# A change to a kernel

A Trainium2 kernel in raw Bass. Each change is traced through the code before it is run; then its result is given, and at the end why.

## The inputs

The reference program's inputs, by name, type and shape:

~~~text
x: float32 [4, 1024, 256]
ctx_1024: float32 [4, 154, 256]
fside_BxSxS2_0: float32 [4, 1024, 154]
L0_attn_cons_vec: float32 [16]
L0_attn_Wq: float32 [256, 256]
L0_attn_bq: float32 [256]
L0_attn_Wk: float32 [256, 256]
L0_attn_bk: float32 [256]
L0_attn_Wv: float32 [256, 256]
L0_attn_bv: float32 [256]
L0_attn_cg_W: float32 [256, 16]
L0_attn_cg_b: float32 [16]
L0_attn_am_W: float32 [16, 16]
L0_attn_am_b: float32 [16]
L0_attn_ca_Win: float32 [256, 768]
L0_attn_ca_bin: float32 [768]
L0_attn_ca_Wout: float32 [256, 256]
L0_attn_ca_bout: float32 [256]
L0_attn_mc_Win: float32 [256, 768]
L0_attn_mc_bin: float32 [768]
L0_attn_mc_Wout: float32 [256, 256]
L0_attn_mc_bout: float32 [256]
L0_attn_Wo: float32 [256, 256]
L0_attn_bo: float32 [256]
L0_xattn_Wq: float32 [256, 256]
L0_xattn_bq: float32 [256]
L0_xattn_Wk: float32 [256, 256]
L0_xattn_bk: float32 [256]
L0_xattn_Wv: float32 [256, 256]
L0_xattn_bv: float32 [256]
L0_xattn_Wo: float32 [256, 256]
L0_xattn_bo: float32 [256]
L0_xattn_distance_scaling: float32 []
L0_ffn_gate_w: float32 [256, 8]
L0_ffn_w_gate: float32 [8, 256, 512]
L0_ffn_w_up: float32 [8, 256, 512]
L0_ffn_w_down: float32 [8, 512, 256]
L0_ffn_ws_gate: float32 [256, 512]
L0_ffn_ws_up: float32 [256, 512]
L0_ffn_ws_down: float32 [512, 256]
~~~

## The kernel

This version passes the check below. Parts that the changes do not touch are left out, as marked.

~~~python
from contextlib import ExitStack
import concourse.bass as bass
from concourse import mybir
F32 = mybir.dt.float32
FR = mybir.dt.float32r
U32 = mybir.dt.uint32
ALU = mybir.AluOpType
ACT = mybir.ActivationFunctionType
AX = mybir.AxisListType
P = 128
B = 4
S = 1024
# ... lines 13 to 15 left out
CH = 512
NT = CH // P
CPB = S // CH
NCH = TOK // CH
NH = 16
HD = H // NH
GH = 4
NG = NH // GH
AH = 32
BH = 4
BHD = H // BH
KC = S // P
# ... lines 28 to 31 left out
EP = 96
LOWEST = -3e38
NE = 8
# ... lines 35 to 37 left out
def mm3(pe, out, la, lb, ra, rb):
    steps = [(x, y) for k in range(len(la)) for x, y in ((la[k], ra[k]), (la[k], rb[k]), (lb[k], ra[k]))]
    for n, (x, y) in enumerate(steps):
        last = pe.matmul(out, x, y, start=(n == 0), stop=(n == len(steps) - 1))
# ... lines 42 to 48 left out
class Kit:
    def __init__(self, nc, stack, name):
        self.nc, self.stack, self.name = nc, stack, name
    def sb(self, name, shape, dt=F32):
        return self.stack.enter_context(self.nc.sbuf_tensor(f"{self.name}_{name}", shape, dt))
    def ps(self, name, shape, dt=F32):
        return self.stack.enter_context(self.nc.psum_tensor(f"{self.name}_{name}", shape, dt))
    def sem(self, name):
        return self.stack.enter_context(self.nc.semaphore(f"{self.name}_{name}"))
# ... lines 58 to 72 left out
def input_projections(nc, A, scr, ident):
    with ExitStack() as stack:
# ... lines 75 to 120 left out
        def _(sp):
            for src, col in ((A["L0_attn_Wq"], Q0), (A["L0_attn_Wk"], K0), (A["L0_attn_Wv"], V0)):
                sp.dma_start(raw[:, :, col:col + H], src.rearrange("(k p) n -> p k n", p=P)).then_inc(w_in, 16)
# ... lines 124 to 133 left out
            sp.dma_start(amr[0:HD, :], A["L0_attn_am_W"]).then_inc(am_in, 16)
            sp.dma_start(amr[HD:HD + 1, :], A["L0_attn_am_b"].rearrange("(o n) -> o n", o=1)).then_inc(am_in, 16)
            sp.dma_start(amr[HD + 1:HD + 2, :], A["L0_attn_cg_b"].rearrange("(o n) -> o n", o=1)).then_inc(am_in, 16)
            sp.wait_ge(cons_set, 1)
            sp.dma_start(cons[0:HD, :], A["L0_attn_cons_vec"].rearrange("(p o) -> p o", o=1), allow_slow_non_contiguous=True).then_inc(cons_in, 16)
# ... lines 139 to 142 left out
            with sp.Fori(0, B) as b:
                for hf in range(CPB):
                    i = 2 * b + hf
                    for s in range(NS):
                        sp.wait_ge(b_done, 4 + NS * i + s + 1)
                        dst, j = dest[s]
                        sp.dma_start(dst[:, bass.ds(b * H + j * P, P), hf * CH:(hf + 1) * CH]
                                     .rearrange("a p n -> p a n"), ab[:, s % 4]).then_inc(part_out[s % 4], 16)
                    for tt in range(NT):
                        sp.wait_ge(ev_dve, 2 + ND * i + ND - NT + tt + 1)
                        tok = hf * CH + tt * P
                        sp.dma_start(v_v[bass.ds(b, 1), tok:tok + P].rearrange("o p g c -> p (o g) c"),
                                     v16[:, hf, tt].rearrange("p (g h) c -> p g (h c)", g=NG)).then_inc(v_out[hf], 16)
                    sp.dma_start(scr["cv"][bass.ds(b * S + hf * CH, CH)].rearrange("(t p) c -> p t c", p=P), v64[:, hf])\
# ... lines 157 to 162 left out
        def _(pool):
# ... lines 164 to 166 left out
            pool.memset(v16[:, :, :, :, HD:HD + 1], 1.0).then_inc(v_set, 1)
            pool.sem_inc(b_done, 4)
            with pool.Fori(0, B) as b:
# ... lines 170 to 175 left out
        def _(pe):
            pe.wait_ge(cons_in, 16)
            pe.wait_ge(am_done, 1)
            for j in range(KH):
                last = pe.matmul(psg[:, j:j + 1], am[:, j * P:(j + 1) * P], cons[:], start=True, stop=True)
            last.then_inc(g_ps, 1)
            def turn(i):
                pe.wait_ge(x_in, 16 * i + 16)
                pe.wait_ge(xb_done, i + 1)
                for kh in range(KH):
                    for tt in range(NT):
                        last = pe.transpose(psx[:, kh, tt * P:(tt + 1) * P], xt[:, tt, kh * P:(kh + 1) * P], ident[:])
                last.then_inc(xT_ps, 1)
            def chunk(i, hf, more):
                pe.wait_ge(xb_done, i + 2)
                la, lb = halves(xa[:, hf]), halves(xb[:, hf])
                for n in range(NB):
# ... lines 193 to 201 left out
                    if kinds[n] == "v":
                        tok = slice((n - NB + NT) * P, (n - NB + NT + 1) * P)
                        mm3(pe, pso[:, n % 2], [x[:, tok] for x in la], [x[:, tok] for x in lb],
                            halves(wa, slice(V0, V0 + 2 * H)), halves(wb, slice(V0, V0 + 2 * H))).then_inc(mm_done, 1)
                    else:
                        w = slice(wcol[n], wcol[n] + P)
# ... lines 208 to 210 left out
            with pe.Fori(0, B - 1) as b:
# ... lines 212 to 216 left out
        def _(act):
            def load(i):
                act.dma_start(xt[:], x_v[bass.ds(i, 1)].rearrange("o p t h -> p (o t) h")).then_inc(x_in, 16)
            def take(i, slot, more):
                act.wait_ge(xT_ps, i + 1)
                act.activation(xa[:, slot], psx[:], ACT.Copy).then_inc(xa_done, 1)
                if more:
                    load(i + 1)
            def chunk(i, hf, ahead):
                for n in range(NB):
                    if n == TURN and ahead:
                        take(i + 1, 1 - hf, ahead > 1)
# ... lines 229 to 239 left out
            load(0)
# ... lines 241 to 243 left out
            with act.Fori(0, B - 1) as b:
# ... lines 245 to 249 left out
        def _(dve):
# ... lines 251 to 253 left out
            for kh in range(KH):
                dve.tensor_copy(raw[:, kh, G0:G0 + H].rearrange("p (h d) -> p h d", h=NH),
                                cg[:, kh].unsqueeze(2).broadcast_to([P, NH, HD])).then_inc(cg_done, 1)
            dve.wait_ge(am_in, 48)
            dve.tensor_copy(am[:].rearrange("p (h d) -> p h d", h=NH),
                            amr[:].unsqueeze(2).broadcast_to([HD + 2, NH, HD])).then_inc(am_done, 1)
# ... lines 260 to 269 left out
                dve.tensor_tensor(xb[:, slot], psx[:], xa[:, slot].bitcast(F32), ALU.subtract).then_inc(xb_done, 1)
            take(0, 0)
            def chunk(b, hf, more):
                i = CPB * b + hf
                for n in range(NB):
                    if n == TURN and more:
                        take(i + 1, 1 - hf)
                    if kinds[n] == "mod":
                        continue
                    if kinds[n] == "q":
                        s, j = split.index(n), n // 2
                        dve.wait_ge(mm_done, NB * i + n + 1)
                        dve.wait_ge(ev_act, NA * i + nth[n - 1] + 1)
                        dve.wait_ge(b_done, NS * i + s + 1)
                        dve.scalar_tensor_tensor(out=t[:, s % 4], in0=pso[:, n % 2], scalar=bias[:, 0, j:j + 1],
                                                 in1=mod[:, j], op0=ALU.add, op1=ALU.mult).then_inc(ev_dve, 1)
                        dve.wait_ge(ev_dve, 2 + ND * i + nth[n] + 1)
                    if kinds[n] == "lin":
                        s = split.index(n)
                        dve.wait_ge(ev_act, NA * i + nth[n] + 1)
                    if kinds[n] != "v":
                        dve.wait_ge(part_out[s % 4], 16 * (NS // 4 * i + s // 4 + 1))
                        dve.tensor_copy(ab[:, s % 4, 0].bitcast(FR), t[:, s % 4]).then_inc(a_done, 1)
                        continue
                    tt = n - NB + NT
                    dve.wait_ge(mm_done, NB * i + n + 1)
                    if tt == 0:
                        dve.wait_ge(v_out[hf], VS * b + VS)
                    dve.tensor_tensor(v16[:, hf, tt, :, 0:HD], pso[:, n % 2, 0:H].rearrange("p (h d) -> p h d", h=NH),
                                      vbias[:, 0:H].rearrange("p (h d) -> p h d", h=NH), ALU.add)
                    dve.tensor_tensor(v64[:, hf, tt], pso[:, n % 2, H:2 * H], vbias[:, H:2 * H], ALU.add).then_inc(ev_dve, 1)
            with dve.Fori(0, B - 1) as b:
                for hf in range(CPB):
                    chunk(b, hf, True)
            for hf in range(CPB):
                chunk(B - 1, hf, hf == 0)
# ... lines 306 to 325 stand in the diff
        mrow_in = [[k.sem(f"mrow_in{n}{h}") for h in range(CPB)] for n in range(NG)]
        m_out = [k.sem(f"m_out{h}") for h in range(CPB)]
# ... lines 328 to 351 stand in the diff
                sp.wait_ge(m_ready, CPB * G + hq + 1)
                turned = scr["m"][hq].rearrange("(c b r) -> b c r", b=4, r=32)
# ... lines 354 to 507 stand in the diff
        HP = 2
        NP = BH // HP
        NSTEP = CPB * KC
        MROW = P - 1
        RING = 4
        ADD0 = RING
        ONES = 32
        PV0 = NSTEP * (NP - 1) + RING
        MAX_LOADS, LOADS = 4, 3
        qs, ks = k.sb("qs", [P, NP, 2, HP, S], FR), k.sb("ks", [P, NP, 2, HP, S], FR)
        vs = k.sb("vs", [P, NP, KC, HP * BHD])
        ones = k.sb("ones", [P, ONES])
        probs = k.sb("probs", [P, RING, HP, CH])
        sums = k.sb("sums", [P, CPB, HP, CH])
        ev, evd = k.sb("ev", [P, CPB, CH]), k.sb("evd", [HP * ONES, CPB, CH])
        m1 = k.sb("m1", [P, CPB, HP * NT])
        mneg, mturn = k.sb("mneg", [P, 32]), k.sb("mturn", [P, 32])
        mrows = k.sb("mrows", [P, CPB, 32], FR)
        pst = k.ps("pst", [P, HP, CH])
        psm = k.ps("psm", [P, 2, 2, CH])
        pacc = k.ps("pacc", [P, CH])
        pden = k.ps("pden", [P, CH])
        filled_q, filled_k, mneg_set = k.sem("filled_q"), k.sem("filled_k"), k.sem("mneg_set")
        loaded_max = [k.sem(f"loaded_max{n}") for n in range(NP)]
        loaded = [k.sem(f"loaded{n}") for n in range(NP)]
        mrow_in = [[k.sem(f"mrow_in{n}{h}") for h in range(CPB)] for n in range(NP)]
        m_out = [k.sem(f"m_out{h}") for h in range(CPB)]
        ev_out = [k.sem(f"ev_out{h}") for h in range(CPB)]
        ones_set = k.sem("ones_set")
        mx_ready, mx_done, m_chain, m_ready, row_moved = (
            k.sem(n) for n in ("mx_ready", "mx_done", "m_chain", "m_ready", "row_moved"))
        st_ready, exp_done, pv_done, acc_out, den_ready, den_out = (
            k.sem(n) for n in ("st_ready", "exp_done", "pv_done", "acc_out", "den_ready", "den_out"))
        sum_done = [k.sem(f"sum_done{j}") for j in range(HP)]
        mx_list = [(hq, j, i) for hq in range(CPB) for j in range(HP) for i in range(NT)]
        NM = len(mx_list)
        HALF = NM // CPB
        FROM = 6
        upto = [0 if s < FROM else 2 * -(-(s - FROM + 1) * NM // (NSTEP - FROM)) for s in range(NSTEP)]
        block = stack.enter_context(nc.Block())
        def adds_before(G, s):
            x = s - RING
            x += x % KC == 0
            return ADD0 + (KC - 1) * (CPB * G + x // KC) + x % KC
        @block.sync
        def _(sp):
            def load(G, slot):
                sp.wait_ge(pv_done, PV0 + NSTEP * (G - NP + 1))
                for dst, src_, n, r, part in ((qs, "q", 0, 0, 0), (ks, "k", 0, 0, 0), (qs, "q", 0, 1, 0), (ks, "k", 0, 1, 1),
                                              (qs, "q", 1, 0, 1), (ks, "k", 1, 0, 0)):
                    sp.dma_start(dst[r * BHD:(r + 1) * BHD, slot, n].bitcast(F32),
                                 src[src_][part, bass.ds(G * P, P)].rearrange("(j d) n -> d j n", j=HP))\
                        .then_inc(loaded[slot] if n else loaded_max[slot], 16)
            def load_v(b, slot):
                sp.dma_start(vs[:, slot], src["v"][bass.ds(b * S, S), slot * P:(slot + 1) * P]
                             .rearrange("(c p) n -> p c n", p=P)).then_inc(loaded[slot], 16)
            def max_row(G, slot, uses, hq):
                sp.wait_ge(m_ready, CPB * G + hq + 1)
                turned = src["m"][hq].rearrange("(c b r) -> b c r", b=4, r=32)
                for q in range(4):
                    sp.dma_start(turned[q], mrows[32 * q:32 * q + HP * NT, hq].bitcast(F32)).then_inc(m_out[hq], 16)
                sp.wait_ge(m_out[hq], 64 * G + 64)
                sp.dma_start(qs[MROW:P, slot, 1, :, hq * CH:(hq + 1) * CH].bitcast(F32),
                             src["m"][hq:hq + 1].rearrange("o (j n) -> o j n", j=HP)).then_inc(mrow_in[slot][hq], 16)
                sp.wait_ge(mrow_in[slot][hq], 16 * uses + 16)
                sp.sem_inc(row_moved, 1)
            def store(G, qh):
                sp.wait_ge(acc_out, CPB * G + qh + 2)
                sp.wait_ge(den_out, CPB * G + qh + 2)
                sp.dma_start(src["out"][bass.ds(G * P, P), qh * CH:(qh + 1) * CH], ev[:, qh]).then_inc(ev_out[qh], 16)
                for j in range(HP):
                    sp.dma_start(src["den"][bass.ds(G * HP + j, 1), qh * CH:(qh + 1) * CH],
                                 evd[j * ONES:j * ONES + 1, qh]).then_inc(ev_out[qh], 16)
            def group(b, g, ahead):
                G = b * NP + g
                store(G, 0)
                if ahead >= 1:
                    max_row(G + 1, (g + 1) % NP, b + (g + 1) // NP, 0)
                if ahead >= 2:
                    load(G + NP, g)
                    load_v(b + 1, g)
                store(G, 1)
                if ahead >= 1:
                    max_row(G + 1, (g + 1) % NP, b + (g + 1) // NP, 1)
            for qh in range(CPB):
                sp.sem_inc(ev_out[qh], 48)
            for slot in range(NP):
                load(slot, slot)
                load_v(0, slot)
            for hq in range(CPB):
                max_row(0, 0, 0, hq)
            with sp.Fori(0, B - 1) as b:
                for g in range(NP):
                    group(b, g, 2)
            for g in range(NP):
                group(B - 1, g, NP - 1 - g)
            for qh in range(CPB):
                sp.wait_ge(ev_out[qh], 48 + 48 * B * NP)
        def add_up(eng, j, G, s):
            qh, kc = divmod(s, KC)
            if kc == 0:
                return
            eng.wait_ge(exp_done, 2 + HP * (NSTEP * G + s) + j + 1)
            adds = (KC - 1) * (CPB * G + qh)
            if kc == 1:
                eng.wait_ge(den_ready, CPB * G + qh + 1)
                before = probs[:, (s - 1) % RING, j]
            else:
                eng.wait_ge(sum_done[j], ADD0 + adds + kc - 1)
                before = sums[:, qh, j]
            eng.tensor_tensor(sums[:, qh, j], before, probs[:, s % RING, j], ALU.add).then_inc(sum_done[j], 1)
        @block.gpsimd
        def _(pool):
            for slot in range(NP):
                pool.memset(qs[BHD:P, slot, 1].bitcast(F32), 0.0).then_inc(filled_q, 1)
            pool.sem_inc(sum_done[1], ADD0)
            pool.wait_ge(filled_q, NP)
            with pool.Fori(0, B) as b:
# ... lines 626 to 629 left out
        def _(pe):
            def maxima(G, slot, uses, lo, hi):
                for u in range(lo, hi):
                    n, kh = divmod(u, 2)
                    hq, j, i = mx_list[n]
                    if u == 0:
                        pe.wait_ge(filled_q, slot + 1)
                        pe.wait_ge(filled_k, slot + 1)
                        pe.wait_ge(loaded_max[slot], 16 * MAX_LOADS * uses + 16 * MAX_LOADS)
                    if kh == 0:
                        pe.wait_ge(mx_done, NM * G + n + 1)
                    q0 = (hq * NT + i) * P
                    last = pe.matmul(psm[:, n % 2, kh], qs[:, slot, 0, j, q0:q0 + P], ks[:, slot, 0, j, kh * CH:(kh + 1) * CH],
                                     start=True, stop=True)
                    if kh == 1:
                        last.then_inc(mx_ready, 1)
            def values(G, slot, s):
                qh, kc = divmod(s, KC)
                pe.wait_ge(exp_done, 2 + HP * (NSTEP * G + s + 1))
                if kc == 0:
                    pe.wait_ge(acc_out, CPB * G + qh + 1)
                for j in range(HP):
                    last = pe.matmul(pacc[j * BHD:(j + 1) * BHD], vs[:, slot, kc, j * BHD:(j + 1) * BHD], probs[:, s % RING, j],
                                     start=(kc == 0), stop=(kc == KC - 1))
                last.then_inc(pv_done, 1)
            def row_sums(G, qh):
                for j in range(HP):
                    pe.wait_ge(sum_done[j], ADD0 + (KC - 1) * (CPB * G + qh + 1))
                pe.wait_ge(den_out, CPB * G + qh + 1)
                for j in range(HP):
                    last = pe.matmul(pden[j * ONES:(j + 1) * ONES], ones[:], sums[:, qh, j], start=True, stop=True)
                last.then_inc(den_ready, 1)
            def group(b, g, more):
                G = b * NP + g
                nxt = (G + 1, (g + 1) % NP, b + (g + 1) // NP)
                pe.wait_ge(loaded[g], 16 * LOADS * b + 16 * LOADS)
                for s in range(NSTEP):
                    qh, kc = divmod(s, KC)
                    if kc == 0:
                        pe.wait_ge(mrow_in[g][qh], 16 * b + 16)
                    lo, hi = (upto[s - 1] if s else 0), upto[s]
                    for j in range(HP):
                        pe.wait_ge(exp_done, HP * (NSTEP * G + s) + j + 1)
                        for n in range(2):
                            last = pe.matmul(pst[:, j], ks[:, g, n, j, kc * P:(kc + 1) * P],
                                             qs[:, g, n, j, qh * CH:(qh + 1) * CH], start=(n == 0), stop=(n == 1))
                        last.then_inc(st_ready, 1)
                        if more:
                            mid = (lo + hi) // 2
                            maxima(*nxt, *((lo, mid) if j == 0 else (mid, hi)))
                        if s > 0 and j == 1:
                            values(G, g, s - 1)
                    if s == KC + 2:
                        row_sums(G, 0)
                values(G, g, NSTEP - 1)
                row_sums(G, 1)
            pe.sem_inc(pv_done, PV0)
# ... lines 687 to 695 left out
        def _(act):
            def copy_out(G, qh):
                act.wait_ge(pv_done, PV0 + NSTEP * G + KC * (qh + 1))
                act.wait_ge(ev_out[qh], 48 * G + 48)
                act.activation(ev[:, qh], pacc[:], ACT.Copy).then_inc(acc_out, 1)
            act.sem_inc(exp_done, 2)
            act.sem_inc(acc_out, 1)
            with act.Fori(0, B) as b:
                for g in range(NP):
                    G = b * NP + g
                    for s in range(NSTEP):
                        qh, kc = divmod(s, KC)
                        for j in range(HP):
                            act.wait_ge(st_ready, HP * (NSTEP * G + s) + j + 1)
                            if j == 0:
                                act.wait_ge(pv_done, PV0 + NSTEP * G + s - RING + 1)
                            act.wait_ge(sum_done[j], adds_before(G, s))
                            act.activation(probs[:, s % RING, j], pst[:, j], ACT.Exp, scale=BHD ** -0.5).then_inc(exp_done, 1)
# ... lines 714 to 717 left out
        def _(dve):
            def maxima(G, lo, hi):
                for n in range(lo // 2, hi // 2):
                    hq, j, i = mx_list[n]
                    dve.wait_ge(mx_ready, NM * G + n + 1)
                    col = j * NT + i
                    dve.tensor_reduce(m1[:, hq, col:col + 1], psm[:, n % 2], AX.XY, ALU.max).then_inc(mx_done, 1)
                    if n % HALF == HALF - 1:
                        finish(G, hq)
            def finish(G, hq):
                dve.wait_ge(mx_done, 2 + NM * G + (hq + 1) * HALF)
                dve.tensor_scalar(mneg[:, 0:HP * NT], m1[:, hq], -1.0, None, ALU.mult).then_inc(m_chain, 1)
                dve.wait_ge(m_chain, 2 * (CPB * G + hq) + 1)
                dve.transpose(mturn[:], mneg[:]).then_inc(m_chain, 1)
                dve.wait_ge(m_chain, 2 * (CPB * G + hq) + 2)
                if not (isinstance(G, int) and G == 0):
                    dve.wait_ge(row_moved, CPB * (G - 1) + hq + 1)
                dve.tensor_copy(mrows[:, hq], mturn[:]).then_inc(m_ready, 1)
            def copy_out(G, qh):
                dve.wait_ge(den_ready, 2 + CPB * G + qh + 1)
                dve.wait_ge(ev_out[qh], 48 * G + 48)
                dve.tensor_copy(evd[:, qh], pden[0:HP * ONES]).then_inc(den_out, 1)
            def group(b, g, more):
                G = b * NP + g
                for s in range(NSTEP):
                    add_up(dve, 0, G, s)
                    if s == KC + 3:
                        copy_out(G, 0)
                    if more:
                        maxima(G + 1, upto[s - 1] if s else 0, upto[s])
                copy_out(G, 1)
# ... lines 749 to 771 left out
def join_attention(nc, A, scr):
    with ExitStack() as stack:
# ... lines 774 to 815 left out
        def _(sp):
# ... lines 817 to 830 left out
            def load(b, hf):
                sp.wait_ge(pb_done, NSP * b + NSP)
                cols = slice(hf * CH, (hf + 1) * CH)
                for c in range(KH):
                    sp.dma_start(r16[:, hf, c], craw_v[bass.ds(b * NH + c * NH // KH, NH // KH), 0:HD, cols]).then_inc(raw_in[hf], 16)
                sp.dma_start(c64[:, hf], scr["cout"][bass.ds(b * H, H), cols].rearrange("(c p) n -> p c n", p=P))\
                    .then_inc(raw_in[hf], 16)
# ... lines 838 to 847 left out
            def store_projected(b, hf):
                i = 2 * b + hf
                for s in range(4):
                    sp.wait_ge(b_done, 4 + 4 * i + s + 1)
                    dst, j = dest[s]
# ... lines 853 to 996 left out
        def _(dve):
# ... lines 998 to 1017 left out
            def spread_sums(b):
                for hf in range(CPB):
                    dve.wait_ge(raw_in[hf], 16 * RAWS * (b + 1))
                for m, (hf, n) in enumerate(spread):
                    if m == NSP // 2:
                        for x in range(2 * KH):
                            dve.wait_ge(cna_done, 2 * KH * b + x + 1)
                            at = (slice(None), x // KH, x % KH)
# ... lines 1026 to 1063 left out
def project_and_norm(nc, A, scr, ident, cross, keep=None):
    with ExitStack() as stack:
# ... lines 1066 to 1112 left out
        def _(sp):
# ... lines 1114 to 1130 left out
            def load(b, hf):
                sp.wait_ge(pb_done, 4 * b + 4)
                cols = slice(hf * CH, (hf + 1) * CH)
                if cross:
                    for c in range(KH):
                        sp.dma_start(c64[:, hf, c], craw_v[bass.ds(b * NH + c * NH // KH, NH // KH), 0:HD, cols])\
                            .then_inc(raw_in[hf], 16)
                else:
                    sp.dma_start(c64[:, hf], scr["cout"][bass.ds(b * H, H), cols].rearrange("(c p) n -> p c n", p=P))\
                        .then_inc(raw_in[hf], 16)
# ... lines 1141 to 1235 left out
        def _(pe):
# ... lines 1237 to 1267 left out
            def turn(b, hf):
# ... lines 1269 to 1272 left out
                for kh in range(KH):
                    for tt in range(NT):
                        last = pe.transpose(turned[hf][:, kh, tt * P:(tt + 1) * P], x1[:, hf, tt, kh * P:(kh + 1) * P], ident[:])
# ... lines 1276 to 1305 left out
        def _(act):
# ... lines 1307 to 1330 left out
            def turn(b, hf):
                act.wait_ge(xT_ready, 2 * b + hf + 1)
                dst = keep[0][:, :, bass.ds(b * S + hf * CH, CH)] if cross else xa[:, hf]
# ... lines 1334 to 1469 left out
def context_projections(nc, A, scr, ident, dist, distT):
    with ExitStack() as stack:
        k = Kit(nc, stack, "cx")
        NE_ = 2 * B
        HB = NE_ // 2
# ... lines 1475 to 1495 left out
        def _(sp):
# ... lines 1497 to 1504 left out
            for s, (j, u) in enumerate(k_units):
                sp.wait_ge(b_done, s + 1)
                for part in range(2):
                    for n in range(2):
                        row = (2 * u + n) * H + j * P
# ... lines 1510 to 1529 left out
        def _(pe):
            pe.wait_ge(ctx_in, 16)
            for n, (kh, u) in enumerate(x_units):
                if n >= 2:
                    pe.wait_ge(xb_done, n - 1)
                for e in range(HB):
                    last = pe.transpose(px[:, n % 2, e, 0:E2], ctx[:, HB * u + e, kh * P:(kh + 1) * P], ident[0:E2, 0:E2])
# ... lines 1537 to 1552 left out
            for n, (b, e, hq) in enumerate(d_units):
# ... lines 1554 to 1556 left out
                for i in range(NT):
                    last = pe.transpose(pd[0:E2, n % 2, i], dist[:, b, hq * NT + i, e * E2:(e + 1) * E2], ident[:])
# ... lines 1559 to 1613 left out
def attend_cross(nc, scr, dist, distT):
    with ExitStack() as stack:
        k = Kit(nc, stack, "ac")
        ONE, LAST = 4 * HD, 6 * HD
        MROW = LAST - 1
        NSTEP = CPB * 2
        qs, ks = k.sb("qs", [LAST, NG, GH, S], FR), k.sb("ks", [LAST, NG, GH, 2, EP], FR)
        vs = k.sb("vs", [EP, NG, 2, GH * AH])
        probs = k.sb("probs", [EP, 2, GH, CH])
        ev = k.sb("ev", [P, CPB, CH])
        bias = k.sb("bias", [P, S // P, S2])
        m1 = k.sb("m1", [P, CPB, GH * NT])
        mneg, mturn = k.sb("mneg", [P, 32]), k.sb("mturn", [P, 32])
        mrows = k.sb("mrows", [P, CPB, 32], FR)
        pst = k.ps("pst", [P, 2, 2, CH])
        psm = k.ps("psm", [P, 2, 2, 2, P])
        pacc = k.ps("pacc", [P, CPB, CH])
        filled_q, filled_k, zeroed, mneg_set, bias_done, mx_seen = (
            k.sem(n) for n in ("filled_q", "filled_k", "zeroed", "mneg_set", "bias_done", "mx_seen"))
        loaded = [k.sem(f"loaded{n}") for n in range(NG)]
        mrow_in = [[k.sem(f"mrow_in{n}{h}") for h in range(CPB)] for n in range(NG)]
        m_out = [k.sem(f"m_out{h}") for h in range(CPB)]
        ev_out = [k.sem(f"ev_out{h}") for h in range(CPB)]
        mx_ready, mx_done, m_chain, m_ready, row_moved = (
            k.sem(n) for n in ("mx_ready", "mx_done", "m_chain", "m_ready", "row_moved"))
        st_ready, add_done, exp_done, pv_done, acc_out = (
            k.sem(n) for n in ("st_ready", "add_done", "exp_done", "pv_done", "acc_out"))
        LOADS = 9
        PV0 = NSTEP * (NG - 1) + 2
        mx_list = [(hq, jp, i) for hq in range(CPB) for jp in range(GH // 2) for i in range(NT)]
        NM = len(mx_list)
        PER = NM // NSTEP
# ... lines 1646 to 1648 left out
            def load(G, slot):
                sp.wait_ge(pv_done, PV0 + NSTEP * (G - NG + 1))
                for r, (qp, kp) in enumerate(((0, 0), (0, 1), (1, 0), (1, 1))):
                    sp.dma_start(qs[r * HD:(r + 1) * HD, slot].bitcast(F32),
                                 scr["xq"][qp, bass.ds(G * GH * HD, GH * HD)].rearrange("(j d) n -> d j n", j=GH))\
                        .then_inc(loaded[slot], 16)
                    sp.dma_start(ks[r * HD:(r + 1) * HD, slot].rearrange("p j e n -> p j (e n)").bitcast(F32),
                                 scr["xk"][kp, bass.ds(G * GH * HD, GH * HD)].rearrange("(j d) n -> d j n", j=GH))\
                        .then_inc(loaded[slot], 16)
                sp.dma_start(vs[:, slot], scr["xv"][bass.ds(G * 2 * EP, 2 * EP)].rearrange("(e p) n -> p e n", p=EP))\
                    .then_inc(loaded[slot], 16)
            def max_row(G, slot, uses, hq):
                sp.wait_ge(m_ready, CPB * G + hq + 1)
                turned = scr["m"][hq].rearrange("(c b r) -> b c r", b=4, r=32)
                for q in range(4):
                    sp.dma_start(turned[q], mrows[32 * q:32 * q + GH * NT, hq].bitcast(F32)).then_inc(m_out[hq], 16)
                sp.wait_ge(m_out[hq], 64 * G + 64)
                sp.dma_start(qs[MROW:LAST, slot, :, hq * CH:(hq + 1) * CH].bitcast(F32),
                             scr["m"][hq:hq + 1].rearrange("o (j n) -> o j n", j=GH)).then_inc(mrow_in[slot][hq], 16)
                sp.wait_ge(mrow_in[slot][hq], 16 * uses + 16)
                sp.sem_inc(row_moved, 1)
            def store(G, qh):
                sp.wait_ge(acc_out, CPB * G + qh + 3)
                sp.dma_start(scr["craw"][bass.ds(G * P, P), qh * CH:(qh + 1) * CH], ev[:, qh]).then_inc(ev_out[qh], 16)
            def group(b, g, ahead):
                G = b * NG + g
                if ahead >= 2:
                    load(G + 2, (g + 2) % NG)
                if ahead >= 1:
                    max_row(G + 1, (g + 1) % NG, b + (g + 1) // NG, 0)
                store(G, 0)
                if ahead >= 1:
                    max_row(G + 1, (g + 1) % NG, b + (g + 1) // NG, 1)
                store(G, 1)
# ... lines 1683 to 1714 left out
            def values(G, slot, s):
                qh, e = divmod(s, 2)
                pe.wait_ge(exp_done, NSTEP * G + s + 1)
                if e == 0:
                    pe.wait_ge(acc_out, CPB * G + qh + 1)
                for j in range(GH):
                    last = pe.matmul(pacc[j * AH:(j + 1) * AH, qh], vs[:, slot, e, j * AH:(j + 1) * AH],
                                     probs[:, s % 2, j], start=(e == 0), stop=(e == 1))
                last.then_inc(pv_done, 1)
# ... lines 1724 to 1754 left out
            def copy_out(G, qh):
                act.wait_ge(pv_done, PV0 + NSTEP * G + 2 * qh + 2)
                act.wait_ge(ev_out[qh], 16 * G + 16)
                act.activation(ev[:, qh], pacc[:, qh], ACT.Copy).then_inc(acc_out, 1)
# ... lines 1759 to 1786 left out
            def finish(G, hq):
                dve.wait_ge(mx_done, 4 + 2 * (NM * G + (hq + 1) * NM // CPB))
                dve.tensor_scalar(mneg[:, 0:GH * NT], m1[:, hq], -1.0, None, ALU.mult).then_inc(m_chain, 1)
                dve.wait_ge(m_chain, 2 * (CPB * G + hq) + 1)
                dve.transpose(mturn[:], mneg[:]).then_inc(m_chain, 1)
                dve.wait_ge(m_chain, 2 * (CPB * G + hq) + 2)
                if not (isinstance(G, int) and G == 0):
                    dve.wait_ge(row_moved, CPB * (G - 1) + hq + 1)
                dve.tensor_copy(mrows[:, hq], mturn[:]).then_inc(m_ready, 1)
# ... lines 1796 to 1831 left out
    for src, at, n in ((gate, G0, KH * D), (up, U0, KH * D), (down, D0, FB * H)):
# ... lines 1833 to 1844 left out
        logits, prob, masked, equal, ranked, first, second = (
            k.sb(n, grid) for n in ("logits", "prob", "masked", "equal", "ranked", "first", "second"))
# ... lines 1847 to 1850 left out
        w_in, wa_done, w_done, rank_set, l_ready, l_done, t_ready, t_done, chain, exp_done = (k.sem(n) for n in (
            "w_in", "wa_done", "w_done", "rank_set", "l_ready", "l_done", "t_ready", "t_done", "chain", "exp_done"))
# ... lines 1853 to 1954 left out
        pg, pu, py = k.ps("pg", [P, 2, CH]), k.ps("pu", [P, 2, CH]), k.ps("py", [P, NT, CH])
# ... lines 1956 to 2106 left out
    scr = {name: nc.dram_tensor("scr_" + name, shape, F32, kind="Internal").ap() for name, shape in dict(
        q=[2, B * H, S], k=[2, B * H, S], v=[B * NG * S, GH * AH], m=[CPB, GH * CH], craw=[B * NH * AH, S],
        cq=[2, B * H, S], ck=[2, B * H, S], cv=[TOK, H], cm=[CPB, 2 * CH], cout=[B * H, S], cden=[B * BH, S],
        mq=[2, B * H, S], mk=[2, B * H, S], mv=[TOK, H], mm=[CPB, 2 * CH], mout=[B * H, S], mden=[B * BH, S],
        rself=[2, B * NH, S], rwide=[2, B * BH, S], comb=[B * H, S], x1=[TOK, H], xq=[2, B * H, S], xk=[2, B * H, 2 * EP], xv=[B * NG * 2 * EP, GH * AH],
        xm=[CPB, GH * CH], xcraw=[B * NH * AH, S]).items()}
# ... lines 2113 to 2164 left out
~~~

## The check

Each version is built for the chip and then run in the instruction-level simulator with its race detector on. The run must end, and the outputs must be finite and agree with the reference within bounds. A version can fail by a data race, a semaphore race, a deadlock, NaN or inf, wrong values, a read of memory that it has not written, or a refusal by the build. The simulator fills memory that was never written with NaN and refuses most reads of bytes that still belong to an earlier tile. The race detector takes semaphore waits and drains, with what follows from them, as order. Queue order serves between TensorE's matmuls and transposes, except in the row-tile case below; on another engine it does not order a compute instruction's write after an earlier compute instruction's read, whatever the distance. It also counts as data races, when nothing orders them, two engines on one PSUM bank and 32-partition quadrant, reads included; two matmuls from different row tiles of one tiling mode into one bank and quadrant; and two Pool instructions in which different Q7 cores both read or both write the same 16 partitions, the cores being counted from each operand's start partition. A wait on an engine's compute instruction covers its earlier compute instructions. Most reads of SBUF or PSUM bytes last written under another tensor's name are refused, padding included.

## Change 1, to the kernel above

~~~diff
--- before.py
+++ after.py
@@ -306,20 +306,24 @@
 def attend_narrow(nc, scr):
     with ExitStack() as stack:
         k = Kit(nc, stack, "an")
-        ONE, LAST = 4 * HD, 6 * HD
-        MROW = LAST - 1
-        NSTEP = CPB * KC
+        HALVES = 2
+        HROW = P // HALVES
+        DATA = 3 * HD
+        KROWS = DATA + 1
+        QKEYS = S // HALVES // P
+        NSTEP = CPB * QKEYS
         RING = 3
-        NST = GH * NSTEP
-        qs, ks = k.sb("qs", [LAST, NG, GH, S], FR), k.sb("ks", [LAST, NG, GH, S], FR)
+        NST = HALVES * GH * NSTEP
+        PVG = HALVES * NSTEP
+        LEAD = 6
+        qs, ks = k.sb("qs", [P, NG, GH, S], FR), k.sb("ks", [P, NG, GH, S // HALVES], FR)
         vs = k.sb("vs", [P, NG, KC, GH * AH])
-        probs = k.sb("probs", [P, 2, GH, CH])
+        probs = k.sb("probs", [P, 2, HALVES, GH, CH])
         ev = k.sb("ev", [P, CPB, CH])
-        m1 = k.sb("m1", [P, CPB, GH * NT])
-        mneg, mturn = k.sb("mneg", [P, 32]), k.sb("mturn", [P, 32])
+        mneg, mturn = k.sb("mneg", [P, CPB, 32]), k.sb("mturn", [P, 32])
         mrows = k.sb("mrows", [P, CPB, 32], FR)
         pst = k.ps("pst", [P, RING, CH])
-        psm = k.ps("psm", [P, 2, 2, CH])
+        psm = k.ps("psm", [P, 2, HALVES, CH])
         pacc = k.ps("pacc", [P, CH])
         filled, filled_first, mneg_set = k.sem("filled"), k.sem("filled_first"), k.sem("mneg_set")
         loaded = [k.sem(f"loaded{n}") for n in range(NG)]
@@ -328,24 +332,33 @@
         ev_out = [k.sem(f"ev_out{h}") for h in range(CPB)]
         mx_ready, mx_done, m_chain, m_ready, row_moved = (
             k.sem(n) for n in ("mx_ready", "mx_done", "m_chain", "m_ready", "row_moved"))
-        st_ready, exp_done, pv_done = (k.sem(n) for n in ("st_ready", "exp_done", "pv_done"))
-        acc_act, acc_dve = k.sem("acc_act"), k.sem("acc_dve")
-        LOADS = 9
-        PV0 = NSTEP * (NG - 1) + 2
+        st_ready, exp_done, pv_done, acc_out = (k.sem(n) for n in ("st_ready", "exp_done", "pv_done", "acc_out"))
+        LOADS = 13
+        PV0 = PVG * (NG - 1) + 4
         mx_list = [(hq, j, i) for hq in range(CPB) for j in range(GH) for i in range(NT)]
         NM = len(mx_list)
+        PER = NM // NSTEP
         block = stack.enter_context(nc.Block())
         def last_use(n):
             return n - RING if n >= RING else max(m for m in range(NST) if m % RING == n) - NST
+        def units_of(G, s):
+            first = PER * (s + LEAD)
+            return (G, first) if first < NM else (G + 1, first - NM)
         @block.sync
         def _(sp):
-            def load(G, slot):
-                sp.wait_ge(pv_done, PV0 + NSTEP * (G - NG + 1))
-                for r, (qp, kp) in enumerate(((0, 0), (0, 1), (1, 0), (1, 1))):
-                    for dst, src, part in ((qs, scr["q"], qp), (ks, scr["k"], kp)):
-                        sp.dma_start(dst[r * HD:(r + 1) * HD, slot].bitcast(F32),
-                                     src[part, bass.ds(G * GH * HD, GH * HD)].rearrange("(j d) n -> d j n", j=GH))\
+            def load(G, slot, first):
+                sp.wait_ge(pv_done, PV0 + PVG * (G - NG + 1))
+                for r, (qp, kp) in enumerate(((0, 0), (0, 1), (1, 0))):
+                    if first and r == 2:
+                        sp.wait_ge(*((filled, 2 * slot) if slot else (filled_first, 2)))
+                    for h in range(HALVES):
+                        at = slice(h * HROW + r * HD, h * HROW + (r + 1) * HD)
+                        sp.dma_start(qs[at, slot].bitcast(F32),
+                                     scr["q"][qp, bass.ds(G * GH * HD, GH * HD)].rearrange("(j d) n -> d j n", j=GH))\
                             .then_inc(loaded[slot], 16)
+                        sp.dma_start(ks[at, slot].bitcast(F32),
+                                     scr["k"][kp, bass.ds(G * GH * HD, GH * HD), h * (S // HALVES):(h + 1) * (S // HALVES)]
+                                     .rearrange("(j d) n -> d j n", j=GH)).then_inc(loaded[slot], 16)
                 sp.dma_start(vs[:, slot], scr["v"][bass.ds(G * S, S)].rearrange("(c p) n -> p c n", p=P))\
                     .then_inc(loaded[slot], 16)
             def max_row(G, slot, uses, hq):
@@ -354,154 +367,174 @@
                 for q in range(4):
                     sp.dma_start(turned[q], mrows[32 * q:32 * q + GH * NT, hq].bitcast(F32)).then_inc(m_out[hq], 16)
                 sp.wait_ge(m_out[hq], 64 * G + 64)
-                sp.dma_start(qs[MROW:LAST, slot, :, hq * CH:(hq + 1) * CH].bitcast(F32),
-                             scr["m"][hq:hq + 1].rearrange("o (j n) -> o j n", j=GH)).then_inc(mrow_in[slot][hq], 16)
-                sp.wait_ge(mrow_in[slot][hq], 16 * uses + 16)
+                for h in range(HALVES):
+                    row = h * HROW + DATA
+                    sp.dma_start(qs[row:row + 1, slot, :, hq * CH:(hq + 1) * CH].bitcast(F32),
+                                 scr["m"][hq:hq + 1].rearrange("o (j n) -> o j n", j=GH)).then_inc(mrow_in[slot][hq], 16)
+                sp.wait_ge(mrow_in[slot][hq], 32 * uses + 32)
                 sp.sem_inc(row_moved, 1)
             def store(G, qh):
-                if qh == 0:
-                    sp.wait_ge(acc_act, G + 2)
-                else:
-                    sp.wait_ge(acc_dve, G + 2)
+                sp.wait_ge(acc_out, CPB * G + qh + 2)
                 sp.dma_start(scr["craw"][bass.ds(G * P, P), qh * CH:(qh + 1) * CH], ev[:, qh]).then_inc(ev_out[qh], 16)
-            def group(b, g, ahead):
+            def group(b, g, ahead, first):
                 G = b * NG + g
                 if ahead >= 2:
-                    load(G + 2, (g + 2) % NG)
+                    load(G + 2, (g + 2) % NG, first and g < 2)
+                max_row(G, g, b, 1)
+                store(G, 0)
                 if ahead >= 1:
                     max_row(G + 1, (g + 1) % NG, b + (g + 1) // NG, 0)
-                store(G, 0)
-                if ahead >= 1:
-                    max_row(G + 1, (g + 1) % NG, b + (g + 1) // NG, 1)
                 store(G, 1)
             for qh in range(CPB):
                 sp.sem_inc(ev_out[qh], 16)
-            load(0, 0)
-            load(1, 1)
-            for hq in range(CPB):
-                max_row(0, 0, 0, hq)
-            with sp.Fori(0, B - 1) as b:
+            load(0, 0, True)
+            load(1, 1, True)
+            max_row(0, 0, 0, 0)
+            for g in range(NG):
+                group(0, g, 2, True)
+            with sp.Fori(1, B - 1) as b:
                 for g in range(NG):
-                    group(b, g, 2)
+                    group(b, g, 2, False)
             for g in range(NG):
-                group(B - 1, g, NG - 1 - g)
+                group(B - 1, g, NG - 1 - g, False)
             for qh in range(CPB):
                 sp.wait_ge(ev_out[qh], 16 + 16 * B * NG)
         @block.gpsimd
         def _(pool):
-            pool.memset(qs[ONE:LAST, 0].bitcast(F32), 0.0).then_inc(filled, 1)
             for slot in range(1, NG):
-                pool.memset(qs[ONE:LAST, slot].bitcast(F32), 0.0).then_inc(filled, 1)
-                pool.memset(ks[ONE:LAST, slot].bitcast(F32), 1.0).then_inc(filled, 1)
+                for h in range(HALVES):
+                    pool.memset(ks[h * HROW + 32:(h + 1) * HROW, slot].bitcast(F32), 1.0).then_inc(filled, 1)
+            def copy_out(G, qh):
+                pool.wait_ge(pv_done, PV0 + PVG * G + PVG // CPB * (qh + 1))
+                pool.wait_ge(ev_out[qh], 16 * G + 16)
+                pool.tensor_copy(ev[:, qh], pacc[:]).then_inc(acc_out, 1)
+            pool.sem_inc(acc_out, 1)
+            with pool.Fori(0, B) as b:
+                for g in range(NG):
+                    for qh in range(CPB):
+                        copy_out(b * NG + g, qh)
         @block.tensor
         def _(pe):
-            def maxima(G, slot, uses, n, kh):
+            def unit(G, slot, uses, n):
                 hq, j, i = mx_list[n]
-                if n == 0 and kh == 0:
-                    pe.wait_ge(filled, 2 * slot + 1)
-                    pe.wait_ge(filled_first, 1)
+                if n == 0:
                     pe.wait_ge(loaded[slot], 16 * LOADS * uses + 16 * LOADS)
-                if kh == 0:
-                    pe.wait_ge(mx_done, NM * G + n + 1)
+                pe.wait_ge(mx_done, NM * G + n + 1)
                 q0 = (hq * NT + i) * P
-                last = pe.matmul(psm[:, n % 2, kh], qs[0:MROW, slot, j, q0:q0 + P], ks[0:MROW, slot, j, kh * CH:(kh + 1) * CH],
-                                 start=True, stop=True)
-                if kh == 1:
-                    last.then_inc(mx_ready, 1)
-            def values(G, slot, s):
-                qh, kc = divmod(s, KC)
-                pe.wait_ge(exp_done, RING + GH * (NSTEP * G + s + 1))
-                if kc == 0:
-                    pe.wait_ge(*((acc_dve, G + 1) if qh == 0 else (acc_act, G + 2)))
+                for h in range(HALVES):
+                    at = slice(h * HROW, h * HROW + DATA)
+                    last = pe.matmul(psm[:, n % 2, h], qs[at, slot, j, q0:q0 + P], ks[at, slot, j], start=True, stop=True)
+                last.then_inc(mx_ready, 1)
+            def pair(G, slot, s, j):
+                qh, c = divmod(s, QKEYS)
+                n = HALVES * (GH * s + j)
+                pe.wait_ge(exp_done, RING + NST * G + max(last_use(n), last_use(n + 1)) + 1)
+                for h in range(HALVES):
+                    at = slice(h * HROW, h * HROW + KROWS)
+                    last = pe.matmul(pst[:, (n + h) % RING], ks[at, slot, j, c * P:(c + 1) * P],
+                                     qs[at, slot, j, qh * CH:(qh + 1) * CH], start=True, stop=True)
+                last.then_inc(st_ready, 1)
+            def values(G, slot, s, h):
+                qh, c = divmod(s, QKEYS)
+                if h == 0:
+                    pe.wait_ge(exp_done, RING + NST * G + HALVES * GH * (s + 1))
+                if c == 0 and h == 0:
+                    pe.wait_ge(acc_out, CPB * G + qh + 1)
                 for j in range(GH):
-                    last = pe.matmul(pacc[j * AH:(j + 1) * AH], vs[:, slot, kc, j * AH:(j + 1) * AH],
-                                     probs[:, s % 2, j], start=(kc == 0), stop=(kc == KC - 1))
+                    last = pe.matmul(pacc[j * AH:(j + 1) * AH], vs[:, slot, h * QKEYS + c, j * AH:(j + 1) * AH],
+                                     probs[:, s % 2, h, j], start=(c == 0 and h == 0), stop=(c == QKEYS - 1 and h == 1))
                 last.then_inc(pv_done, 1)
-            def group(b, g, more):
+            def step(b, g, s, before, more):
                 G = b * NG + g
-                nxt = (G + 1, (g + 1) % NG, b + (g + 1) // NG)
-                for s in range(NSTEP):
-                    qh, kc = divmod(s, KC)
-                    if kc == 0:
-                        pe.wait_ge(mrow_in[g][qh], 16 * b + 16)
-                    for j in range(GH):
-                        n = GH * s + j
-                        pe.wait_ge(exp_done, RING + NST * G + last_use(n) + 1)
-                        pe.matmul(pst[:, n % RING], ks[:, g, j, kc * P:(kc + 1) * P], qs[:, g, j, qh * CH:(qh + 1) * CH],
-                                  start=True, stop=True).then_inc(st_ready, 1)
-                        if s > 0 and j == 2:
-                            values(G, g, s - 1)
-                        if more and j % 2 == 0:
-                            for kh in range(2):
-                                maxima(*nxt, 2 * s + j // 2, kh)
-                values(G, g, NSTEP - 1)
+                qh, c = divmod(s, QKEYS)
+                if c == 0:
+                    pe.wait_ge(mrow_in[g][qh], 32 * b + 32)
+                ahead, n0 = units_of(0, s)
+                for j in range(GH):
+                    pair(G, g, s, j)
+                    if before is not None and j % 2 == 0:
+                        values(*before, j // 2)
+                    if ahead == 0:
+                        unit(G, g, b, n0 + j)
+                    elif more:
+                        unit(G + 1, (g + 1) % NG, b + (g + 1) // NG, n0 + j)
+            def rest(b, g, more):
+                G = b * NG + g
+                for s in range(1, NSTEP):
+                    step(b, g, s, (G, g, s - 1), more)
             pe.sem_inc(pv_done, PV0)
-            for n in range(NM):
-                for kh in range(2):
-                    maxima(0, 0, 0, n, kh)
+            pe.wait_ge(filled_first, 2)
+            for n in range(PER * LEAD):
+                unit(0, 0, 0, n)
+            step(0, 0, 0, None, True)
             with pe.Fori(0, B - 1) as b:
                 for g in range(NG):
-                    group(b, g, True)
+                    rest(b, g, True)
+                    step(b + (g + 1) // NG, (g + 1) % NG, 0, (b * NG + g, g, NSTEP - 1), True)
             for g in range(NG):
-                group(B - 1, g, g < NG - 1)
+                rest(B - 1, g, g < NG - 1)
+                if g < NG - 1:
+                    step(B - 1, g + 1, 0, ((B - 1) * NG + g, g, NSTEP - 1), g + 1 < NG - 1)
+            for h in range(HALVES):
+                values(B * NG - 1, NG - 1, NSTEP - 1, h)
         @block.scalar
         def _(act):
-            def group(b, g):
-                G = b * NG + g
-                for s in range(NSTEP):
-                    for j in range(GH):
-                        act.wait_ge(st_ready, GH * (NSTEP * G + s) + j + 1)
-                        if j == 0:
-                            act.wait_ge(pv_done, PV0 + NSTEP * G + s - 1)
-                        act.activation(probs[:, s % 2, j], pst[:, (GH * s + j) % RING], ACT.Exp, scale=HD ** -0.5).then_inc(exp_done, 1)
-                    if s == KC:
-                        act.wait_ge(pv_done, PV0 + NSTEP * G + KC)
-                        act.wait_ge(ev_out[0], 16 * G + 16)
-                        act.activation(ev[:, 0], pacc[:], ACT.Copy).then_inc(acc_act, 1)
             act.sem_inc(exp_done, RING)
-            act.sem_inc(acc_act, 1)
             with act.Fori(0, B) as b:
                 for g in range(NG):
-                    group(b, g)
+                    G = b * NG + g
+                    for s in range(NSTEP):
+                        for j in range(GH):
+                            act.wait_ge(st_ready, GH * (NSTEP * G + s) + j + 1)
+                            if j == 0:
+                                act.wait_ge(pv_done, PV0 + PVG * G + HALVES * (s - 1))
+                            for h in range(HALVES):
+                                act.activation(probs[:, s % 2, h, j], pst[:, (HALVES * (GH * s + j) + h) % RING], ACT.Exp,
+                                               scale=HD ** -0.5).then_inc(exp_done, 1)
         @block.vector
         def _(dve):
-            def maxima(G, lo, hi):
-                for n in range(lo, hi):
-                    hq, j, i = mx_list[n]
-                    dve.wait_ge(mx_ready, NM * G + n + 1)
-                    col = j * NT + i
-                    dve.tensor_reduce(m1[:, hq, col:col + 1], psm[:, n % 2], AX.XY, ALU.max).then_inc(mx_done, 1)
+            def unit(G, n):
+                hq, j, i = mx_list[n]
+                dve.wait_ge(mx_ready, NM * G + n + 1)
+                col = j * NT + i
+                if n % (NM // CPB) == 0:
+                    dve.wait_ge(m_chain, CPB * G + hq)
+                dve.tensor_reduce(mneg[:, hq, col:col + 1], psm[:, n % 2], AX.XY, ALU.max, negate=True).then_inc(mx_done, 1)
             def finish(G, hq, first):
                 dve.wait_ge(mx_done, 2 + NM * G + (hq + 1) * NM // CPB)
-                dve.tensor_scalar(mneg[:, 0:GH * NT], m1[:, hq], -1.0, None, ALU.mult).then_inc(m_chain, 1)
-                dve.wait_ge(m_chain, 2 * (CPB * G + hq) + 1)
-                dve.transpose(mturn[:], mneg[:]).then_inc(m_chain, 1)
-                dve.wait_ge(m_chain, 2 * (CPB * G + hq) + 2)
+                dve.transpose(mturn[:], mneg[:, hq]).then_inc(m_chain, 1)
+                dve.wait_ge(m_chain, CPB * G + hq + 2)
                 if not first:
                     dve.wait_ge(row_moved, CPB * (G - 1) + hq + 1)
                 dve.tensor_copy(mrows[:, hq], mturn[:]).then_inc(m_ready, 1)
-            def group(b, g, more):
-                G = b * NG + g
-                if more:
-                    for hq in range(CPB):
-                        maxima(G + 1, hq * NM // CPB, (hq + 1) * NM // CPB)
-                        finish(G + 1, hq, False)
-                dve.wait_ge(pv_done, PV0 + NSTEP * G + NSTEP)
-                dve.wait_ge(ev_out[1], 16 * G + 16)
-                dve.tensor_copy(ev[:, 1], pacc[:]).then_inc(acc_dve, 1)
+            def units(G, s, more, first):
+                ahead, n0 = units_of(0, s)
+                if ahead and not more:
+                    return
+                for n in range(n0, n0 + PER):
+                    unit(G + ahead, n)
+                    if n % (NM // CPB) == NM // CPB - 1:
+                        finish(G + ahead, mx_list[n][0], first and not ahead)
+            def group(b, g, more, first):
+                for s in range(NSTEP):
+                    units(b * NG + g, s, more, first)
             dve.sem_inc(mx_done, 2)
-            dve.sem_inc(acc_dve, 1)
+            dve.sem_inc(m_chain, 1)
             dve.memset(mneg[:], 0.0).then_inc(mneg_set, 1)
-            dve.memset(ks[ONE:LAST, 0].bitcast(F32), 1.0).then_inc(filled_first, 1)
+            for h in range(HALVES):
+                dve.memset(ks[h * HROW + 32:(h + 1) * HROW, 0].bitcast(F32), 1.0).then_inc(filled_first, 1)
             dve.wait_ge(mneg_set, 1)
-            for hq in range(CPB):
-                maxima(0, hq * NM // CPB, (hq + 1) * NM // CPB)
-                finish(0, hq, True)
-            with dve.Fori(0, B - 1) as b:
+            for n in range(PER * LEAD):
+                unit(0, n)
+                if n % (NM // CPB) == NM // CPB - 1:
+                    finish(0, mx_list[n][0], True)
+            for g in range(NG):
+                group(0, g, True, g == 0)
+            with dve.Fori(1, B - 1) as b:
                 for g in range(NG):
-                    group(b, g, True)
+                    group(b, g, True, False)
             for g in range(NG):
-                group(B - 1, g, g < NG - 1)
+                group(B - 1, g, g < NG - 1, False)
 def attend_wide(nc, src, name):
     with ExitStack() as stack:
         k = Kit(nc, stack, name)
~~~

### Trace

1. Diff in order.
- Constants: `HALVES`, `HROW`, `DATA`, `KROWS`, `QKEYS`, `NSTEP`, `PVG`, `LEAD`. `qs` and `ks` become two stacked 64-row halves, `probs` gains a half axis, `m1` goes and `mneg` gains `CPB`.
- Semaphores: `acc_act` and `acc_dve` become one `acc_out`. `LOADS` is 13 and `PV0` is `PVG * (NG - 1) + 4`.
- Sync: `load` per half with a fill wait, `max_row` with two row writes, `store` on `acc_out`, and a new group order with the first trip peeled.
- Pool: memsets of `ks` per half, plus a new `copy_out` from `pacc` to `ev`.
- PE: `unit`, `pair`, `values` per half, `step`, `rest`.
- Scalar: only the exponentials remain, two per pair. Its copy of `pacc` is gone.
- Vector: a negated reduce straight into `mneg`, and a `finish` without the multiply. Its copy of `pacc` is gone.

2. Sizes. `LAST = 6 * HD` partitions had to fit in 128, and the stacked `[0:MROW]` operands fit HD = 16. So DATA = 48, KROWS = 49, HROW = 64, QKEYS = 4, NSTEP = 8, PVG = 16, NST = 64, NM = 32, PER = 4 and PV0 = 52. PSUM: `pst` 3 banks, `psm` 4, `pacc` 1, so 8 of 8. SBUF per partition: `qs` 64 KiB, `ks` 32, `vs` 16, `probs` 32, `ev` 4. That is about 148 KiB, below the earlier `qs`+`ks`+`vs`+`probs` total of 160 KiB plus `ev`. Space closes.

3. Fill against load. The memsets cover rows 32..63 and 96..127 of `ks`. Does the r == 2 DMA (rows 32..47 and 96..111) race them? Slot 0 waits `(filled_first, 2)`; slots 1, 2 and 3 wait `filled` at 2, 4 and 6, which are exactly Pool's counts after each slot. Slots 2 and 3 are first loaded in `group(0, g, 2, True)` with g < 2, so the flag is true. Rows 0..31 are untouched by the memsets. The DMA count per slot is 3 * 2 * 2 + 1 = 13 = `LOADS`. Row 48 of `ks` keeps 1.0, and row 48 of `qs` comes from `max_row`, whose 32 increments match `mrow_in ... 32 * b + 32`. Nothing unwritten is read.

4. PE row tiles. `unit` starts at partitions 0 and 64 and writes `psm[:, n % 2, 0]` and `[.., 1]`, which are different banks. `pair` writes `pst` banks (n) % 3 and (n + 1) % 3, also different. Can a pair land on a bank an earlier pair still writes? For n = 2 the banks are 2 and 0; `last_use(3)` = 0, so `exp_done` is awaited at RING + 1, and that exponential waited for `st_ready`. For n = 0, `last_use(0)` is 63 - 64 = -1 and `last_use(1)` is 61 - 64 = -3, giving 3 + 64G. That is the preset at G = 0 and all 64 exponentials of the earlier group afterwards. `values` contracts all 128 rows, so its four column tiles may share `pacc`.

5. Exponentials. `act.wait_ge(pv_done, PV0 + PVG * G + HALVES * (s - 1))`: at G = 0, s = 0 this is 50 against a preset of 52. At s = 2 it is 54, meaning both halves of step 0 are done, which frees `probs[:, 0]`. At s = 7 it is 64, so step 5 is done. Good.

6. Maxima. `units_of(0, s)` gives first units 24 and 28 for s = 0 and 1, then units 0..20 of G + 1 for s = 2..7. The prologue does 24 units, so each group gets 32. `finish` for hq = 0 comes after unit 15 (s = 5 of the group before) and for hq = 1 after unit 31 (s = 1 of its own group). Reuse of `mneg[:, hq]`: the wait `m_chain >= 2G + hq` with preset 1 covers transpose number 2(G - 1) + hq, whose completion gives 2G + hq. Exact. Does the transpose overwrite `mturn` while the earlier copy still reads it? Its `mx_done` wait covers reduces issued after that copy, hence the copy too.

7. Sync order. It is `max_row(G, 1)`, `store(G, 0)`, `max_row(G + 1, 0)`, `store(G, 1)`. The m_ready targets are 2G + 2 and then 2G + 3, matching the finish order. `row_moved` at 2(G - 1) + hq + 1 is the count after row (G - 1, hq). `load(0, ...)` needs pv_done >= 52 - 48 = 4, which is preset. No cycle appears.

8. Evacuation counts. `copy_out` waits `pv_done` at 52 + 16G + 8 or + 16, which are the ends of qh = 0 and 1. `acc_out` is preset to 1; PE at c == 0 waits 2G + qh + 1, so `pacc` is restarted only after the earlier copy, and `store` waits 2G + qh + 2. As ordering of `pacc` and `ev` between the engines this holds.

9. Is the copy legal on its engine? The line is `pool.tensor_copy(ev[:, qh], pacc[:]).then_inc(acc_out, 1)` inside `@block.gpsimd`, and `pacc = k.ps("pacc", [P, CH])` is PSUM. The Trainium skill's PSUM page says that GpSimd has no PSUM read or write port, and that any GpSimd operation with a PSUM operand fails the compiler back end's verifier with "GPSIMD Instructions cannot access PSUM". Before the change the two copies ran on ScalarE (`act.activation(ev[:, 0], pacc[:], ACT.Copy)`) and VectorE (`dve.tensor_copy(ev[:, 1], pacc[:])`), both of which may read PSUM. No branch skips the Pool copy; it is emitted for every g and qh in `Fori(0, B)`.

10. Remaining places. `negate=True` on the max reduce gives the sign that the multiply gave. The Pool memsets start at partitions 32 and 96 and span 32 rows, which are SBUF and ordinary. The final values of the last group are issued after the loops, with both halves.

11. Weighing. The counts and space close. The Pool read of PSUM is certain on every schedule and is met while building, before any simulated instruction. The forecast is a refusal by the build.

Verdict before the run: the build refuses it (chance of passing: 3 in 100).

### Result

The version was refused by the build.

~~~text
ValueError: I-2163 (InstTensorCopy): ins[0], tensor 'an_pacc', is in PSUM, which the Pool engine (nc.gpsimd) cannot read or write, and the compiler refuses it. Issue this instruction on nc.vector or nc.scalar, or give it a tensor in SBUF
  line 2152, in decoder_layer: attend_narrow(nc, scr)
  line 402, in attend_narrow: @block.gpsimd
  line 415, in _: copy_out(b * NG + g, qh)
  line 410, in copy_out: pool.tensor_copy(ev[:, qh], pacc[:]).then_inc(acc_out, 1)
~~~

## Trying a fix

Step 9 of the trace found this fault: the message's `an_pacc`, `ins[0]` of `InstTensorCopy`, is the PSUM operand of `pool.tensor_copy` in `copy_out`. A repair needs a PSUM reader; Vector keeps Scalar to exponentials, with each copy placed after PE's closing `values`.

~~~diff
--- before.py
+++ after.py
@@ -405,13 +405,4 @@
                 for h in range(HALVES):
                     pool.memset(ks[h * HROW + 32:(h + 1) * HROW, slot].bitcast(F32), 1.0).then_inc(filled, 1)
-            def copy_out(G, qh):
-                pool.wait_ge(pv_done, PV0 + PVG * G + PVG // CPB * (qh + 1))
-                pool.wait_ge(ev_out[qh], 16 * G + 16)
-                pool.tensor_copy(ev[:, qh], pacc[:]).then_inc(acc_out, 1)
-            pool.sem_inc(acc_out, 1)
-            with pool.Fori(0, B) as b:
-                for g in range(NG):
-                    for qh in range(CPB):
-                        copy_out(b * NG + g, qh)
         @block.tensor
         def _(pe):
@@ -516,7 +507,17 @@
                     if n % (NM // CPB) == NM // CPB - 1:
                         finish(G + ahead, mx_list[n][0], first and not ahead)
+            def copy_out(G, qh):
+                dve.wait_ge(pv_done, PV0 + PVG * G + PVG // CPB * (qh + 1))
+                dve.wait_ge(ev_out[qh], 16 * G + 16)
+                dve.tensor_copy(ev[:, qh], pacc[:]).then_inc(acc_out, 1)
             def group(b, g, more, first):
+                G = b * NG + g
                 for s in range(NSTEP):
-                    units(b * NG + g, s, more, first)
+                    units(G, s, more, first)
+                    if s == 0 and not first:
+                        copy_out(G - 1, 1)
+                    if s == QKEYS:
+                        copy_out(G, 0)
+            dve.sem_inc(acc_out, 1)
             dve.sem_inc(mx_done, 2)
             dve.sem_inc(m_chain, 1)
@@ -536,4 +537,5 @@
             for g in range(NG):
                 group(B - 1, g, g < NG - 1, False)
+            copy_out(B * NG - 1, 1)
 def attend_wide(nc, src, name):
     with ExitStack() as stack:
~~~

Vector may read PSUM, and the preset, waits and increments of `acc_out` keep their counts. PE closes each half inside step 4 or the next group's step 0, and needs the copy only in step 5 or step 1, so Vector's placement after the matching `units` leaves no cycle. The remaining risk is a race or a value fault that the refusal hid in the stacked halves; the counts recomputed for them close. Chance of passing: 82 in 100.

The patched version passed the check.

The run confirms that Vector may take both copies with `acc_out` counts unchanged; it was a simulator run, not one on a chip. The patch cures the fault. It gives up Pool as a separate queue for the copies, which now wait their turn among Vector's reductions. One phrase is too wide: "inside step 4 or the next group's step 0" fails for the last group, whose closing `values` and copy follow the loops.

## Why change 1 failed

The deciding rule is in the Trainium skill's PSUM page: GpSimd can neither read nor write PSUM, whatever the schedule or the semaphore values. In the kernel before the change the same accumulator was copied out on engines that may read it, `act.activation(ev[:, 0], pacc[:], ACT.Copy)` and `dve.tensor_copy(ev[:, 1], pacc[:])`.

On a chip. The build refuses this version, so no program exists and nothing reaches a chip.

The trace in hindsight. The forecast was right. Step 9 decided it, by pairing the Pool copy with the `k.ps` declaration of `pacc`. The recounts agree: 148 KiB against 160 KiB plus `ev`, 13 loads per slot, `PV0` 52, `exp_done` at 3 + 64G for n = 0, and `m_ready` targets 2G + 2 and 2G + 3. Step 2 inferred HD = 16, because the line that sets `H` is left out; `P` = `HP * BHD` supports it. The refusal itself tests none of the ordering in steps 3 to 8. The patched version keeps the loads, fills, PE order and maxima of this change, so its pass clears them in the simulator only, with the copies in Vector's queue; the exact failing schedule was not run. The trace named no second fault, and the patched version showed none.

To carry over. When a change moves an accumulator's evacuation to another engine, look up where the source tensor is allocated before counting semaphores: a tensor from `k.ps` cannot be an operand of an `nc.gpsimd` instruction.
